# A change to a kernel

A Trainium2 kernel in raw Bass. Each change is traced through the code before it is run; then its result is given, and at the end why.

## The inputs

The reference program's inputs, by name, type and shape:

~~~text
L0_attn_a_x: float32 [8, 256, 128]
L0_attn_a_in_proj_w: float32 [4, 512, 128]
L0_attn_a_conv_w: float32 [4, 256, 4]
L0_attn_a_conv_b: float32 [4, 256]
L0_attn_a_x_proj_w: float32 [4, 40, 256]
L0_attn_a_dt_proj_w: float32 [4, 256, 8]
L0_attn_a_dt_proj_b: float32 [4, 256]
L0_attn_a_A_log: float32 [4, 256, 16]
L0_attn_a_D: float32 [4, 256]
L0_attn_a_out_proj_w: float32 [4, 128, 256]
L0_attn_b_w_qkv: float32 [384, 128]
L0_attn_b_b_qkv: float32 [384]
L0_attn_b_w_proj: float32 [128, 128]
L0_attn_b_b_proj: float32 [128]
L0_attn_b_pos_independent: float32 [32, 2]
L0_ffn_w_gate: float32 [352, 128]
L0_ffn_w_up: float32 [352, 128]
L0_ffn_w_down: float32 [128, 352]
~~~

## The kernel

This version passes the check below. Parts that the changes do not touch are left out, as marked.

~~~python
from contextlib import ExitStack
import numpy as np
import concourse.bass as bass
from concourse import mybir
P = 128
F32 = mybir.dt.float32
BF16 = mybir.dt.bfloat16
U32 = mybir.dt.uint32
ALU = mybir.AluOpType
ACT = mybir.ActivationFunctionType
AX = mybir.AxisListType.X
BATCH, SEQ, DIM = 8, 256, 128
TOKENS = BATCH * SEQ
TILES = TOKENS // P
DEPTH, STATE, CONV, RANK = 4, 16, 4, 8
INNER = 2 * DIM
HALVES = INNER // P
BANK = 512
# ... lines 19 to 22 left out
FK = [P, P, FFN - 2 * P]
# ... lines 24 to 30 left out
HEADS, HD = 16, 8
STRIPS = 4
HGROUPS = HEADS // STRIPS
STRIP = P // STRIPS
# ... lines 35 to 47 left out
    def wait(self, eng, step, turn=0):
# ... lines 49 to 52 left out
class Core:
    def __init__(self, nc, ctx):
# ... lines 55 to 63 left out
        self.one = self.sb("one", [P, 1])
# ... lines 65 to 67 left out
        self.ring = ctx.enter_context(nc.psum_tensor("ring", [P, 4 * BANK], F32))
        self.acc = ctx.enter_context(nc.psum_tensor("acc", [P, 4 * BANK], F32))
    def sb(self, name, shape, dt=F32, ctx=None):
        return (ctx or self.ctx).enter_context(self.nc.sbuf_tensor(name, shape, dt))
    def sem(self, name):
        return self.ctx.enter_context(self.nc.semaphore(name))
# ... lines 74 to 77 left out
        self.core = core
# ... lines 79 to 95 left out
    def scalar(self, a):
        nc, c = self.core.nc, self.core
        self.dve.wait(a, "moments")
        nc.scalar.activation(c.lnvar[:, :], c.meanvar[:, :, 1], ACT.Ln, bias=c.eps[:, :]).then_inc(self.act.sem, 1)
        self.act.wait(a, "log")
        nc.scalar.activation(c.rstd[:, :], c.lnvar[:, :], ACT.Exp, scale=-0.5).then_inc(self.act.sem, 1)
PAIRS = BATCH // 2
PT = 2 * SEQ
NPAIR = DEPTH * PAIRS
SUBS = 16
SG = 4
NSUB = NPAIR * SUBS
HALF = P // 2
CHAN = CONV + 2 + STATE
CB, DSKIP, ALOG = CONV, CONV + 1, CONV + 2
XP_COLS = 64
C_ROW, B_ROW = 16, 32
DECAYS, HIDS, PRODS = 4, 5, 3
HSUMS = SUBS // 2
class Ring:
    def __init__(self, core, banks, s_u, s_delta):
        self.banks, self.s_u, self.s_delta = banks, s_u, s_delta
        self.s_full = core.sem("ring_bank_filled")
        self.s_act, self.s_dve = core.sem("ring_bank_read_by_scalar"), core.sem("ring_bank_read_by_vector")
        self.order, self.nth, self.reader = [], {}, {}
        for n in range(-1, NPAIR + 1):
            self.plan(n)
        act = dve = 0
        for kind, n in self.order:
# ... lines 125 to 148 left out
    def bank(self, kind, n):
        at = self.nth[kind, n] % 2
        return self.banks[:, at * BANK:(at + 1) * BANK]
    def wait_free(self, t, kind, n):
        at = self.nth[kind, n] - 2
# ... lines 154 to 164 left out
def mamba_stage(core, x, w_xi, w_z, w_xp, w_dt, w_out, chan, ident_in, c_rows, diag_rows, w_ffn, norm):
    nc, ident = core.nc, core.ident
    inj = core.acc[:, :].rearrange("p (b n) -> p b n", b=2)
    y = core.ring[:, 0:2 * BANK]
    core.minus_step = core.sb("minus_step", [P, 1])
    with ExitStack() as stage:
        def sb(name, shape, dt=F32):
            return core.sb(name, shape, dt, stage)
        cur = sb("cur", [P, BATCH, SEQ])
        xpad = sb("xpad", [P, HALVES, 2, SEQ + CONV - 1])
        ident_pair = sb("ident_pair", [P, HALF])
        wxi = sb("wxi", [P, 2, INNER])
        diag_cw = sb("diag_cw", [P, 2, HALVES, CONV, HALF])
        wz = sb("wz", [P, 2, INNER])
        wx = sb("wx", [P, 2, HALVES, XP_COLS])
        wd = sb("wd", [P, 2, INNER])
        diag_d = sb("diag_d", [P, 2, HALVES, HALF])
        wo = sb("wo", [P, 2, HALVES, DIM])
        ch = sb("ch", [P, 2, HALVES, CHAN])
        a_exp = sb("a_exp", [P, HALVES, STATE])
        a_neg = sb("a_neg", [P, 2, HALVES, STATE])
        u = sb("u", [P, 2, HALVES, PT])
        gate = sb("gate", [P, 2, HALVES, PT])
        delta = sb("delta", [P, 2, HALVES, PT])
        soft = sb("soft", [P, 2, HALVES, SEQ])
        du = sb("du", [P, HALVES, 2, SEQ])
        du_t = sb("du_t", [P, 2, 2, 2 * INNER])
        b_t = sb("b_t", [P, 2, SG * 4, SG])
        b_diag = sb("b_diag", [P, 2, 4, HALF * SG])
        bc = sb("bc", [P, 2, SEQ])
        c_rep = sb("c_rep", [P, SG, SG, PT])
        decay = sb("decay", [P, DECAYS, SG, SEQ])
        hid = sb("hid", [P, HIDS, SG, SEQ])
        prod = sb("prod", [P, PRODS, HALVES, SG, SEQ])
        yg = sb("yg", [P, HALVES, PT])
        zeros = sb("zeros", [P, HALF * SG])
        spare = prod[:, 1:3].rearrange("p a h s n -> p (a h s n)")
        places = iter(range(3))
        def place(name, shape):
            if shape[-1] != WCOLS or name == "deq":
                return sb(f"ffn_{name}", shape)
            at = next(places) * WCOLS
            return spare[:, at:at + WCOLS] if len(shape) == 2 else spare[:, at:at + WCOLS].unsqueeze(1)
        core.stage = "ffn_weights"
        ffn_weights = Weights(core, place, core.stage, w_ffn)
        sem = core.sem
        s_const, s_set, s_mask = sem("ident_loaded"), sem("pads_set"), sem("mask_set")
        s_x = [sem(f"x{p}_loaded") for p in range(PAIRS)]
        s_w, s_wxi, s_chan = sem("weights_loaded"), sem("in_proj_loaded"), sem("channels_loaded")
# ... lines 214 to 217 left out
        s_crep = [sem(f"c{g}_spread") for g in range(SG)]
# ... lines 219 to 221 left out
        s_diag0, s_diag1 = sem("first_diagonals"), sem("second_diagonals")
        s_zero, s_diag_rows = sem("zeros_set"), sem("diagonal_rows_stored")
        s_rows0 = [sem(f"diagonal_rows{i}_zeroed") for i in range(2)]
# ... lines 225 to 227 left out
        ring = Ring(core, core.ring[:, 2 * BANK:4 * BANK], s_u, s_delta)
        x_t = x.rearrange("b (c p) d -> p (b c) d", p=P)
        W_LOADS = 6
        def seqs(p):
            return slice(2 * p, 2 * p + 2)
        def tiles(p):
            return slice(4 * p, 4 * p + 4)
# ... lines 235 to 242 left out
        with nc.Block(no_gpsimd_drain=True) as block:
            @block.sync
            def _(sp):
                def weights(la):
# ... lines 247 to 250 left out
                    for e in range(2):
                        sp.dma_start(wd[e * HALF:e * HALF + RANK + 1, b, :], w_dt[la]).then_inc(s_w, 16)
                    sp.dma_start(wz[:, b, :], w_z[la]).then_inc(s_w, 16)
                    sp.dma_start(wo[:, b, :, :], w_out[la]).then_inc(s_w, 32)
                def c_store(n):
                    ring.wait_read(sp, "xp", n)
                    for e in range(2):
                        at = e * HALF + C_ROW
                        for q in range(2):
                            dst = c_rows[n % 2, :, e, :].rearrange("s (j q r) -> s q j r", j=2, q=2)[:, q]
                            sp.dma_start(dst, in_time(bc[at:at + STATE, n % 2, :])[:, :, q]).then_inc(s_scr, 16)
                def c_landed(n):
                    sp.wait_ge(s_scr, 64 * (n + 1))
                def c_spread(n, g):
                    if n:
                        sp.wait_ge(s_prod, (n - 1) * SUBS + 4 * g + 4)
                    rows = c_rows[n % 2, g * SG:(g + 1) * SG].rearrange("s e t -> s (e t)")
                    sp.dma_start(c_rep[:, g, :, :], rows.unsqueeze(0).broadcast_to([P, SG, PT])).then_inc(s_crep[g], 16)
                def b_store(n):
                    if n >= NPAIR:
                        return
                    ring.wait_read(sp, "bt1", n)
                    if n < 2:
                        sp.wait_ge(s_rows0[n], 16)
                    else:
                        for half in s_bd:
                            sp.wait_ge(half, 16 * (2 * n - 3))
                    z = diag_rows[n % 2]
                    (row, _), (block, _), (one, _) = z.ap
                    for j in range(2):
                        dst = bass.AP(z.tensor, z.offset + j * HALF * row, [[row + SG * one, HALF], [block, SG * 4], [one, SG]])
                        sp.dma_start(dst, b_t[j * HALF:(j + 1) * HALF, n % 2, :, :]).then_inc(s_diag_rows, 16)
                def diagonals(G):
                    if G >= NPAIR * SG:
                        return
                    n, g = G // SG, G % SG
                    sp.wait_ge(s_diag_rows, 32 * (n + 1))
                    need(sp, s_inj, 4 * (G - 1))
                    sp.dma_start(b_diag[:, G % 2], diag_rows[n % 2, :, 4 * g:4 * g + 4, :]).then_inc(s_bd[G % 2], 16)
                def zero_rows(i):
                    sp.wait_ge(s_zero, 1)
                    sp.dma_start(diag_rows[i], zeros[:, :].unsqueeze(1).broadcast_to([P, SG * 4, HALF * SG])).then_inc(s_rows0[i], 16)
                sp.dma_start(core.resid[:, tiles(0), :], x_t[:, tiles(0), :]).then_inc(s_x[0], 16)
                sp.dma_start(ident[:, :], ident_in).then_inc(s_const, 16)
                weights(0)
                sp.dma_start(core.resid[:, tiles(1), :], x_t[:, tiles(1), :]).then_inc(s_x[1], 16)
                for p in range(2, PAIRS):
                    sp.dma_start(core.resid[:, tiles(p), :], x_t[:, tiles(p), :]).then_inc(s_x[p], 16)
                ffn_weights.load(sp)
                zero_rows(0)
                c_store(0)
                c_landed(0)
                c_spread(0, 0)
                b_store(0)
                c_spread(0, 1)
# ... lines 306 to 308 left out
                for n in range(NPAIR):
# ... lines 310 to 314 left out
                    for g in range(1, SG):
# ... lines 316 to 324 left out
            @block.tensor
            def _(t):
                def first_turn(p):
                    t.wait_ge(s_norm, p + 1)
                    for i in range(4):
                        last = nc.tensor.transpose(core.acc[:, p * BANK + i * P:p * BANK + (i + 1) * P], core.normed[:, 4 * p + i, :], ident[:, :])
                    last.then_inc(s_turn, 1)
                def second_xi():
                    t.wait_ge(s_cur1, PAIRS - 1)
                    for h in range(HALVES):
                        nc.tensor.matmul(core.acc[:, (2 + h) * BANK:(3 + h) * BANK], wxi[:, 0, h * P:(h + 1) * P], cur[:, seqs(1), :],
# ... lines 336 to 346 left out
                def conv(n, taps):
# ... lines 348 to 355 left out
                    for k in taps:
                        for i in range(2):
                            rows = slice(i * HALF, (i + 1) * HALF)
                            out, done = (y[:, i * BANK:(i + 1) * BANK], s_conv1) if n == 1 else (ring.bank(f"conv{i}", n), ring.s_full)
                            for h in range(HALVES):
                                last = nc.tensor.matmul(out[h * HALF:(h + 1) * HALF, :], diag_cw[rows, lay(n) % 2, h, k, :],
                                                        xpad[rows, h, :, k:k + SEQ], start=(k == 0), stop=(k == CONV - 1))
# ... lines 363 to 370 left out
                def xp(n):
# ... lines 372 to 375 left out
                    for h in range(HALVES):
                        for e in range(2):
                            last = nc.tensor.matmul(out[e * HALF:(e + 1) * HALF, 0:SEQ], wx[:, lay(n) % 2, h, :],
                                                    u[:, n % 2, h, e * SEQ:(e + 1) * SEQ], start=(h == 0), stop=(h == HALVES - 1))
                    last.then_inc(ring.s_full, 1)
                def bt(n):
                    for e in range(2):
                        ring.wait_free(t, f"bt{e}", n)
                        ring.wait_read(t, "xp", n)
                        at = slice(e * HALF + B_ROW, e * HALF + B_ROW + STATE)
# ... lines 386 to 389 left out
                def dt(n):
# ... lines 391 to 393 left out
                    for h in range(HALVES):
                        for e in range(2):
                            at = slice(e * HALF, e * HALF + RANK + 1)
# ... lines 397 to 400 left out
                def dut(n, e):
# ... lines 402 to 404 left out
                    for q in range(2):
                        for h in range(HALVES):
                            at = q * INNER + h * P
# ... lines 408 to 426 left out
                def inject(K):
                    if K >= NSUB:
                        return
                    n, (g, h, e) = K // SUBS, sub(K % SUBS)
                    need(t, s_scan, K - 1)
                    if K % SUBS in (0, 2):
                        ring.wait_read(t, f"dut{e}", n)
                    if K == 0:
                        t.wait_ge(s_diag0, 1)
                    elif K == 4:
                        t.wait_ge(s_diag1, 1)
                    elif K % 4 == 0:
                        t.wait_ge(s_bd[K // 4 % 2], K // 8 * 16)
                    if K == 1:
                        t.wait_ge(s_xpad1, 2)
                    for q in range(2):
                        for j in range(2):
                            rows = slice(j * HALF, (j + 1) * HALF)
                            at = j * BANK + q * HALF * SG
                            for m in range(2):
                                chans = q * INNER + h * P + m * HALF
                                last = nc.tensor.matmul(inj[m * HALF:(m + 1) * HALF, K % 2, at:at + HALF * SG],
                                                        du_t[rows, n % 2, e, chans:chans + HALF], b_diag[rows, K // 4 % 2, e * 2 + q, :],
                                                        start=True, stop=True)
                    last.then_inc(s_inj, 1)
                def skip(n):
                    need(t, s_gated, n)
                    if n == 0:
                        t.wait_ge(s_u, 4)
                    t.wait_ge(s_diag, lay(n) + 1)
                    ring.wait_read(t, "conv1", n)
                    for i in range(2):
                        rows = slice(i * HALF, (i + 1) * HALF)
                        for h in range(HALVES):
                            last = nc.tensor.matmul(y[h * HALF:(h + 1) * HALF, i * BANK:(i + 1) * BANK], diag_d[rows, lay(n) % 2, h, :],
                                                    u[rows, n % 2, h, :], start=True, stop=False, skip_group_check=True)
                    last.then_inc(s_skip, 1)
                def add_states(H, parts=range(2)):
                    e = H % 2
                    for part in parts:
                        if part == 0:
                            t.wait_ge(s_prod, 2 * H + 2)
                        for s in (2 * part, 2 * part + 1):
                            for i in range(2):
                                rows = slice(i * HALF, (i + 1) * HALF)
                                at = slice(i * BANK + e * SEQ, i * BANK + (e + 1) * SEQ)
                                for h in range(HALVES):
                                    last = nc.tensor.matmul(y[h * HALF:(h + 1) * HALF, at], ident[rows, rows], prod[rows, H % PRODS, h, s, :],
                                                            start=False, stop=(H % HSUMS >= HSUMS - 2 and s == SG - 1), skip_group_check=True)
                        if part:
                            last.then_inc(s_sum, 1)
# ... lines 478 to 493 left out
                for n in range(NPAIR):
                    more, H = n + 1 < NPAIR, n * HSUMS
                    for k in range(SUBS):
# ... lines 497 to 499 left out
                        if k == 0 and n:
                            add_states(H - 2)
                        if k == 1 and n:
                            add_states(H - 1, [0])
# ... lines 504 to 507 left out
                        if k == 3 and n:
                            add_states(H - 1, [1])
                        if k == 4:
                            if more:
                                dt(n + 1)
                            skip(n)
                            add_states(H, [0])
                        if k == 5:
                            add_states(H, [1])
                            add_states(H + 1, [0])
                        if k == 6:
                            add_states(H + 1, [1])
                            add_states(H + 2, [0])
                        if k == 7:
                            add_states(H + 2, [1])
                        if k == 8 and n:
                            out(n - 1)
                        if k == 8 and n == 0:
                            z(0, 0)
                            z(0, 1)
                        if k == 9 and more:
                            z(n + 1, 0)
                            z(n + 1, 1)
                        if not more and k in (9, 10, 11):
                            turn_weights(k - 9)
                        if k == 10:
                            add_states(H + 3)
                        if k == 11:
                            if more:
                                dut(n + 1, 0)
                                dut(n + 1, 1)
                            add_states(H + 4, [0])
                        if k == 12:
                            if n + 2 < NPAIR:
                                xi(n + 2, 0)
                                xi(n + 2, 1)
                            add_states(H + 4, [1])
                        if k == 13:
                            add_states(H + 5)
                        if k in (14, 15) and n + 2 < NPAIR:
                            conv(n + 2, range(2 * (k - 14), 2 * (k - 13)))
                        if k == 15 and not more:
                            add_states(H + 6)
                add_states(NPAIR * HSUMS - 1)
                out(NPAIR - 1)
            @block.scalar
            def _(a):
# ... lines 555 to 559 left out
                def first_copy():
                    a.wait_ge(s_turn, 1)
                    src = core.acc[:, 0:BANK].rearrange("p (b t) -> p b t", b=2)
# ... lines 563 to 579 left out
                def silu_u(n):
                    for h in range(HALVES):
# ... lines 582 to 588 left out
                        src = y[:, h * BANK:(h + 1) * BANK] if n == 1 else ring.bank(f"conv{h}", n)
# ... lines 590 to 592 left out
                    nc.scalar.activation(gate[:, n % 2], gate[:, n % 2], ACT.Silu).then_inc(s_gate, 1)
                def read_weights(m):
                    kind = ("gate", "up", "down")[m]
                    ring.wait_filled(a, kind, NPAIR - 1)
                    ffn_weights.scalar(a, m, ring.bank(kind, NPAIR - 1)).then_inc(ring.s_act, 1)
                def read_xp(n):
                    if n >= 2:
                        a.wait_ge(s_scr, 64 * (n - 1))
                    ring.wait_filled(a, "xp", n)
                    src = ring.bank("xp", n)[:, 0:SEQ].rearrange("p (j q r) -> p j q r", j=2, q=2)
                    nc.scalar.activation(in_time(bc[:, n % 2, :]), src, ACT.Identity, bias=ident_pair[:, RANK:RANK + 1]).then_inc(ring.s_act, 1)
                def read_bt(n):
                    if n >= 2:
                        a.wait_ge(s_diag_rows, 32 * (n - 1))
                    for e in range(2):
                        ring.wait_filled(a, f"bt{e}", n)
                        dst = b_t[:, n % 2].rearrange("p (g a) s -> p g a s", g=SG)[:, :, 2 * e:2 * e + 2, :].rearrange("p g q s -> p q g s")
                        src = ring.bank(f"bt{e}", n)[:, 0:2 * STATE].rearrange("p (q g s) -> p q g s", q=2, s=SG)
                        nc.scalar.activation(dst, src, ACT.Copy).then_inc(ring.s_act, 1)
                def magnitude(n, e):
                    ring.wait_filled(a, f"dt{e}", n)
                    need(a, s_delta, 2 * n - 1 + e)
                    src = ring.bank(f"dt{e}", n).rearrange("p (h t) -> p h t", h=HALVES)
                    nc.scalar.activation(soft[:, e], src, ACT.Abs).then_inc(s_abs, 1)
                def softplus_exp(n):
                    a.wait_ge(s_abs, 2 * n + 2)
                    nc.scalar.activation(soft[:, :, :, :], soft[:, :, :, :], ACT.Exp, scale=-1.0).then_inc(s_exp, 2)
                def softplus_log(n):
                    a.wait_ge(s_exp, 2 * n + 2)
                    nc.scalar.activation(soft[:, :, :, :], soft[:, :, :, :], ACT.Ln, bias=core.one[:, :]).then_inc(s_log, 2)
                def first_softplus(e):
# ... lines 624 to 627 left out
                    nc.scalar.activation(soft[:, e], soft[:, e], ACT.Ln, bias=core.one[:, :]).then_inc(s_log, 1)
# ... lines 629 to 638 left out
                def read_dut(n, e):
                    need(a, s_inj, (n - 1) * SUBS)
                    ring.wait_filled(a, f"dut{e}", n)
                    nc.scalar.activation(du_t[:, n % 2, e, :], ring.bank(f"dut{e}", n), ACT.Copy).then_inc(ring.s_act, 1)
                def decays(K):
                    if K >= NSUB:
                        return
                    n, (g, h, e) = K // SUBS, sub(K % SUBS)
                    if K % SUBS in (0, 2):
                        a.wait_ge(s_delta, 2 * n + e + 1)
                    if K % SUBS == 0:
                        a.wait_ge(s_aneg, lay(n) + 1)
                    need(a, s_scan, K - DECAYS + 1)
                    for s in range(SG):
                        at = g * SG + s
                        last = nc.scalar.activation(decay[:, K % DECAYS, s, 1:], delta[:, n % 2, h, e * SEQ + 1:(e + 1) * SEQ], ACT.Exp,
# ... lines 655 to 668 left out
                a.wait_ge(s_mask, 1)
# ... lines 670 to 721 left out
            @block.vector
            def _(v):
                nc.vector.memset(core.eps[:, :], LN_EPS).then_inc(s_set, 1)
                nc.vector.memset(core.one[:, :], 1.0).then_inc(s_set, 1)
# ... lines 726 to 737 left out
                def first_norm(p):
                    v.wait_ge(s_mom, p + 1)
                    v.wait_ge(s_rstd, p + 1)
                    for i in range(4 * p, 4 * p + 4):
                        last = nc.vector.tensor_scalar(core.normed[:, i, :], core.resid[:, i, :], core.meanvar[:, i, 0:1],
                                                       core.rstd[:, i:i + 1], ALU.subtract, ALU.mult)
                    last.then_inc(s_norm, 1)
                def first_copy(p):
                    v.wait_ge(s_turn, p + 1)
                    src = core.acc[:, p * BANK:(p + 1) * BANK].rearrange("p (b t) -> p b t", b=2)
                    nc.vector.tensor_copy(cur[:, seqs(p), :], src).then_inc(s_cur1, 1)
                def first_diagonals():
                    v.wait_ge(s_mask, 1)
                    ring.wait_read(v, "bt1", 0)
                    shape = [P, 4, HALF, SG]
                    dst = b_diag[:, 0].rearrange("p a (r s) -> p a r s", s=SG)
                    one = ident_pair[:, :].unsqueeze(1).unsqueeze(3).broadcast_to(shape)
                    nc.vector.tensor_tensor(dst, one, b_t[:, 0, 0:4, :].unsqueeze(2).broadcast_to(shape), ALU.mult).then_inc(s_diag0, 1)
                def softplus(n, e):
                    v.wait_ge(s_log, 2 * n + e + 1)
                    src = ring.bank(f"dt{e}", n).rearrange("p (h t) -> p h t", h=HALVES)
                    nc.vector.scalar_tensor_tensor(delta[:, n % 2, :, e * SEQ:(e + 1) * SEQ], src, 0.0, soft[:, e], ALU.max,
                                                   ALU.add).then_inc(s_delta, 1)
                def first_times_u(e):
                    v.wait_ge(s_delta, e + 1)
                    ring.wait_read(v, "conv1", 0)
                    left, right = (m[:, 0, :, e * SEQ:(e + 1) * SEQ].rearrange("p h (j q r) -> p h q j r", j=2, q=2) for m in (delta, u))
                    dst = du[:, :, e, :].rearrange("p h (q j r) -> p h q j r", q=2, j=2)
                    for h in range(HALVES):
                        last = nc.vector.tensor_tensor(dst[:, h], left[:, h], right[:, h], ALU.mult)
                    last.then_inc(s_du, 1)
                def second_pad():
                    ring.wait_filled(v, "conv1", 0)
                    for h in range(HALVES):
                        v.wait_ge(s_xi1, h + 1)
                        src = core.acc[:, (2 + h) * BANK:(3 + h) * BANK].rearrange("p (b t) -> p b t", b=2)
                        nc.vector.tensor_copy(xpad[:, h, :, CONV - 1:], src).then_inc(s_xpad1, 1)
                def scans(K):
                    v.wait_ge(s_inj, K + 1)
                    v.wait_ge(s_dec, K + 1)
                    need(v, s_prod, K - HIDS + 1)
                    rows = inj[:, K % 2, :].rearrange("p (t s) -> p s t", s=SG)
                    for s in range(SG):
                        last = nc.vector.tensor_tensor_scan(hid[:, K % HIDS, s, :], decay[:, K % DECAYS, s, :], rows[:, s, :], 0.0,
                                                            ALU.mult, ALU.add)
# ... lines 783 to 785 left out
                    v.wait_ge(s_gate, n + 1)
                    if n:
                        ring.wait_filled(v, "out", n - 1)
                    nc.vector.tensor_tensor(yg[:, :, :].rearrange("p h t -> p (h t)"), y, gate[:, n % 2].rearrange("p h t -> p (h t)"),
                                            ALU.mult).then_inc(s_gated, 1)
                def add_out(n):
                    ring.wait_filled(v, "out", n)
                    at = core.resid[:, tiles(n % PAIRS), :].rearrange("p t d -> p (t d)")
                    nc.vector.tensor_tensor(at, at, ring.bank("out", n), ALU.add).then_inc(ring.s_dve, 1)
                first_stats(0)
                first_norm(0)
                v.wait_ge(s_const, 16)
                nc.vector.tensor_tensor(ident_pair[:, :], ident[:, 0:HALF], ident[:, HALF:P], ALU.add).then_inc(s_mask, 1)
                first_stats(1)
                first_norm(1)
                first_stats(2)
                first_stats(3)
                first_copy(1)
                first_norm(2)
                first_norm(3)
                ffn_weights.vector_scales(v)
                first_copy(2)
                first_copy(3)
                ffn_weights.quant.vector_exponent(v, 0)
                first_diagonals()
                softplus(0, 0)
# ... lines 812 to 816 left out
                for n in range(NPAIR):
                    for k in range(SUBS):
                        K = n * SUBS + k
                        scans(K)
# ... lines 821 to 834 left out
            @block.gpsimd
            def _(p):
                def layer_weights(la):
                    b = la % 2
                    p.wait_ge(s_chan, 16 * (la + 1))
                    p.wait_ge(s_mask, 1)
                    one = ident_pair[:, :].unsqueeze(1).unsqueeze(1).broadcast_to([P, HALVES, CONV, HALF])
                    taps = ch[:, b, :, 0:CONV].unsqueeze(3).broadcast_to([P, HALVES, CONV, HALF])
                    nc.gpsimd.tensor_tensor(diag_cw[:, b], one, taps, ALU.mult).then_inc(s_taps, 1)
                    for h in range(HALVES):
                        last = nc.gpsimd.tensor_scalar(diag_d[:, b, h, :], ident_pair[:, :], ch[:, b, h, DSKIP:DSKIP + 1], None, ALU.mult)
                    last.then_inc(s_diag, 1)
                def second_diagonals():
                    p.wait_ge(s_mask, 1)
                    ring.wait_read(p, "bt1", 0)
                    shape = [P, 4, HALF, SG]
                    dst = b_diag[:, 1].rearrange("p a (r s) -> p a r s", s=SG)
                    one = ident_pair[:, :].unsqueeze(1).unsqueeze(3).broadcast_to(shape)
                    nc.gpsimd.tensor_tensor(dst, one, b_t[:, 0, 4:8, :].unsqueeze(2).broadcast_to(shape), ALU.mult).then_inc(s_diag1, 1)
                def times_u(n):
                    ring.wait_read(p, "dt1", n)
                    ring.wait_read(p, "conv1", n)
                    ring.wait_filled(p, "dut1", n - 1)
                    by_q = "p h (e j q r) -> p (h e) q j r"
                    left, right = (m[:, n % 2].rearrange(by_q, e=2, j=2, q=2) for m in (delta, u))
                    dst = du[:, :, :, :].rearrange("p h e (q j r) -> p (h e) q j r", q=2, j=2)
                    for q in range(2):
                        last = nc.gpsimd.tensor_tensor(dst[:, :, q], left[:, :, q], right[:, :, q], ALU.mult)
                    last.then_inc(s_du, 2)
                def products(K):
                    n, (g, h, e) = K // SUBS, sub(K % SUBS)
                    p.wait_ge(s_scan, K + 1)
                    if K == 2:
                        p.wait_ge(ffn_weights.quant.s_dequant, 1)
                    if K % 4 == 0:
                        p.wait_ge(s_crep[g], 16 * (n + 1))
                    if K % 2 == 0:
                        need(p, s_sum, K // 2 - PRODS + 1)
                    at = slice(e * SEQ, (e + 1) * SEQ)
                    nc.gpsimd.tensor_tensor(prod[:, K // 2 % PRODS, h], hid[:, K % HIDS, :, :], c_rep[:, g, :, at], ALU.mult).then_inc(s_prod, 1)
                nc.gpsimd.memset(zeros[:, :], 0.0).then_inc(s_zero, 1)
# ... lines 876 to 889 left out
class Norm:
    def __init__(self, core, tag):
        self.core = core
        self.offset = core.sb(f"{tag}_offset", [P, TILES])
        self.s_stats, self.s_mom, self.s_log, self.s_rstd, self.s_off, self.s_norm = (
            core.sem(f"{tag}_{n}") for n in ("stats", "moments", "logvar", "rstd", "offset", "normed"))
    def tiles(self, c):
        return slice(c * CH_TILES, (c + 1) * CH_TILES)
    def vector_moments(self, v, c):
        nc, core = self.core.nc, self.core
# ... lines 900 to 907 left out
        nc, core, at = self.core.nc, self.core, self.tiles(c)
# ... lines 909 to 913 left out
        nc, core = self.core.nc, self.core
# ... lines 915 to 920 left out
    def vector_offset(self, v, c):
        core, at = self.core, self.tiles(c)
        v.wait_ge(self.s_mom, c + 1)
        v.wait_ge(self.s_rstd, c + 1)
        core.nc.vector.scalar_tensor_tensor(self.offset[:, at], core.meanvar[:, at, 0], -1.0, core.rstd[:, at], ALU.mult,
                                            ALU.mult).then_inc(self.s_off, 1)
    def scalar_normalise(self, a, c):
        nc, core = self.core.nc, self.core
        a.wait_ge(self.s_rstd, c + 1)
        a.wait_ge(self.s_off, c + 1)
        for i in range(c * CH_TILES, (c + 1) * CH_TILES):
            last = nc.scalar.activation(core.normed[:, i, :], core.resid[:, i, :], ACT.Identity, bias=self.offset[:, i:i + 1],
                                        scale=core.rstd[:, i:i + 1])
        last.then_inc(self.s_norm, 1)
class Rounder:
    def __init__(self, core, sb, tag, blocks, depth=2):
        self.core, self.blocks, self.depth = core, blocks, depth
# ... lines 938 to 950 left out
    def spread(self, ap):
        return ap.unsqueeze(2).broadcast_to([P, self.blocks, BLK])
# ... lines 953 to 980 left out
    def vector_round(self, v, c):
# ... lines 982 to 984 left out
        nc.vector.scalar_tensor_tensor(value, step, HALF_STEP, value, ALU.add, ALU.add).then_inc(self.s_round.sem, 1)
        self.s_round.wait(v, "shifted", c)
        nc.vector.scalar_tensor_tensor(value, value, HALF_STEP, step, ALU.subtract, ALU.subtract).then_inc(self.s_round.sem, 1)
    def pool_dequant(self, p, dst, c):
        i = c % self.depth
        self.s_round.wait(p, "rounded", c)
        self.core.nc.gpsimd.tensor_tensor(dst, self.blocked(self.value[:, i, :]), self.spread(self.scale[:, i, :]),
# ... lines 992 to 994 left out
        self.core, self.norm = core, norm
# ... lines 996 to 1008 left out
class Weights:
    def __init__(self, core, sb, tag, w_ffn):
        self.core, self.w_ffn = core, w_ffn
# ... lines 1012 to 1026 left out
    def tensor(self, t, m, bank):
# ... lines 1028 to 1030 left out
        for j in range(FTILES):
            at = (m * FTILES + j) * P
            rows, cols = (P, P) if m < 2 else (FK[j], FK[j])
            last = nc.tensor.transpose(bank[0:rows, j * P:(j + 1) * P], deq[:, at:at + cols], ident[:, :])
        return last
    def scalar(self, a, m, bank):
        nc, core = self.core.nc, self.core
# ... lines 1038 to 1042 left out
def ffn_stage(core, tag, norm, inputs=None, attention=None, out=None):
    nc, ring, acc, ident = core.nc, core.ring, core.acc, core.ident
    core.stage = tag
    with ExitStack() as stage:
        def sb(name, shape, dt=F32):
            return core.sb(f"{tag}_{name}", shape, dt, stage)
# ... lines 1049 to 1059 left out
        def bank(t, n):
            return t[:, n * BANK:(n + 1) * BANK]
# ... lines 1062 to 1066 left out
        with nc.Block(no_gpsimd_drain=True) as block:
            @block.sync
            def _(sp):
                if attention:
                    attention.load(sp)
                if out is not None:
                    to = out.rearrange("b (c p) d -> p (b c) d", p=P)
                    ends = [2, 4, 6, 7, 8]
                    for i, (first, end) in enumerate(zip([0] + ends, ends)):
                        sp.wait_ge(s_add, end)
                        at = slice(2 * first, 2 * end)
                        sp.dma_start(to[:, at, :], core.resid[:, at, :]).then_inc(s_out, 16)
                    sp.wait_ge(s_out, 16 * len(ends))
            @block.vector
            def _(v):
# ... lines 1082 to 1090 left out
                def add(k):
                    v.wait_ge(s_down, k + 1)
                    at = resid_flat[:, k * 2 * P:(k + 1) * 2 * P]
                    nc.vector.tensor_tensor(at, at, down_bank[k % 2], ALU.add).then_inc(s_add, 1)
# ... lines 1095 to 1108 left out
                for k in range(HSTEPS + 3):
# ... lines 1110 to 1123 left out
                    if k >= 5:
                        add(k - 5)
# ... lines 1126 to 1131 left out
                for k in range(HSTEPS - 2, HSTEPS):
                    add(k)
# ... lines 1134 to 1138 left out
            @block.gpsimd
# ... lines 1140 to 1164 left out
            @block.tensor
# ... lines 1166 to 1223 left out
            @block.scalar
# ... lines 1225 to 1280 left out
class Banks:
    def __init__(self, core):
        ring, acc = core.ring, core.acc
        self.space = {"s0": ring[:, 0:2 * BANK], "s1": ring[:, 2 * BANK:4 * BANK], "t0": acc[:, 0:BANK], "t1": acc[:, BANK:2 * BANK],
                      "v": acc[:, 2 * BANK:3 * BANK], "a": acc[:, 3 * BANK:4 * BANK]}
# ... lines 1286 to 1288 left out
        self.at = {}
        self.use("t0", "x", 0), self.use("v", "v", 0)
        for kind, name in (("q0", "s1"), ("q1", "s0"), ("q2", "t0"), ("k2", "t1"), ("q3", "s1")):
# ... lines 1292 to 1298 left out
        self.at[kind, n] = (name, self.uses[name])
# ... lines 1300 to 1316 left out
    per, at = 2 * GROUPS // CHUNKS, []
# ... lines 1318 to 1334 left out
        for kind, when in (("x", 4), ("q", 6), ("k", 8)):
# ... lines 1336 to 1340 left out
class AttentionTiles:
    LOADS = 7 + 4 * STRIPS
    def __init__(self, core, w_qkv, w_p, b_qk, b_v, b_p, pos_q, pos_k, w_strip, b_strip, mask_in):
# ... lines 1344 to 1353 left out
        self.core, self.banks, self.norm = core, Banks(core), Norm(core, "att")
        self.s_load = core.sem("att_loaded")
        self.plain = [(self.wqkv[:, :, :], w_qkv), (self.wstrip[:, :, :, :], w_strip), (self.wp[:, :], w_p), (self.bqk[:, :], b_qk),
                      (self.bv[:, :], b_v.unsqueeze(0).broadcast_to([P, DIM])),
                      (self.bp[:, :], b_p.unsqueeze(0).broadcast_to([P, DIM])), (self.mask[:, :], mask_in)]
        assert len(self.plain) + 4 * STRIPS == self.LOADS
    def load(self, sp):
        for dst, src in self.plain:
            sp.dma_start(dst, src).then_inc(self.s_load, 16)
        for a in range(2):
            for j in range(STRIPS):
                count = self.pos[a].shape[1]
                rows = slice(j * STRIP + HD, j * STRIP + HD + count)
                src = self.pos[a][j].unsqueeze(1).broadcast_to([count, CHUNKS, HGROUPS * CH])
                sp.dma_start(self.qk[rows, a].rearrange("p c g b n -> p c (g b n)"), src).then_inc(self.s_load, 16)
# ... lines 1369 to 1380 left out
    def tensor_strips(self, t, g):
        nc, banks = self.core.nc, self.banks
        banks.wait_read(t, "x", 0)
        for a in range(2):
# ... lines 1385 to 1387 left out
            at = a * BANK if g != 2 else 0
            last = nc.tensor.matmul(banks.bank(kind, 0)[:, at:at + BANK], self.wstrip[:, a, g, :], self.xT[:, :], start=True, stop=True)
            if a == 1 or g == 2:
                banks.fill(last, kind, 0)
    def vector_strips(self, v, g):
        nc, banks, qk = self.core.nc, self.banks, self.qk
        for a in range(2) if g == 2 else (slice(0, 2),):
# ... lines 1395 to 1398 left out
            banks.read(nc.vector.tensor_tensor(at, at, src, ALU.add), kind, 0)
def attention_stage(core, tiles, x):
    nc, ident = core.nc, core.ident
    qk, xT, banks, norm = tiles.qk, tiles.xT, tiles.banks, tiles.norm
    with ExitStack() as stage:
        def sb(name, shape, dt=F32):
            return core.sb(f"att_{name}", shape, dt, stage)
# ... lines 1406 to 1410 left out
        probs = sb("probs", [P, 3, STRIPS, BANK])
# ... lines 1412 to 1420 left out
        per = 2 * GROUPS // CHUNKS
        def chunk(c):
            return slice(c * CH_TILES, (c + 1) * CH_TILES)
# ... lines 1424 to 1428 left out
        def strip(j):
            return slice(j * STRIP, j * STRIP + MAX_ROW + 1)
# ... lines 1431 to 1434 left out
        with nc.Block(no_gpsimd_drain=True) as block:
            @block.sync
            def _(sp):
                for c in range(1, CHUNKS):
                    for a, kind in enumerate("qk"):
                        banks.wait_read(sp, kind, c)
                        for j in range(STRIPS):
                            dst = qk[j * STRIP:j * STRIP + HD, a, c].rearrange("p g b n -> p g (b n)")
                            sp.dma_start(dst, dense[j * STRIP:(j + 1) * STRIP, a, :]).then_inc(s_strip, 16)
            @block.tensor
            def _(t):
# ... lines 1446 to 1509 left out
                def mix(g):
# ... lines 1511 to 1516 left out
                    for c in range(2):
                        for j in range(STRIPS):
                            rows = slice(j * STRIP, j * STRIP + HD + 1)
                            v = vals[:, 2 * b + c, hg * STRIPS + j, :]
                            pT = probs[:, g % 3, j, :]
                            if c == 0:
                                nc.tensor.matmul(om[rows, 0:SEQ], v, pT[:, 0:SEQ], start=True, stop=False, skip_group_check=True)
                            else:
                                last = nc.tensor.matmul(om[rows, P:SEQ], v, pT[:, SEQ:SPAN], start=False, stop=True, skip_group_check=True)
# ... lines 1526 to 1571 left out
            @block.vector
            def _(v):
                def values(c):
                    banks.wait_filled(v, "v", c)
                    dst = vals[:, chunk(c), :, 0:HD]
                    src = banks.bank("v", c).rearrange("p (t h d) -> p t h d", t=CH_TILES, d=HD)
                    bias = tiles.bv[:, :].rearrange("p (h d) -> p h d", d=HD).unsqueeze(1).broadcast_to([P, CH_TILES, HEADS, HD])
                    banks.read(nc.vector.tensor_tensor(dst, src, bias, ALU.add), "v", c)
                def peaks(u):
                    b, hg, js = where(u)
                    g, at = u // 2, slice(js[0] * STRIP + MAX_ROW, js[1] * STRIP + MAX_ROW + 1, STRIP)
# ... lines 1583 to 1588 left out
                def add_row(g):
# ... lines 1590 to 1592 left out
                    banks.read(nc.vector.tensor_tensor(q, q, banks.bank("peak", g)[:, 0:SEQ], ALU.add), "peak", g)
                def normalise_heads(g):
# ... lines 1595 to 1601 left out
                    dst = ctx[:, b % 2, :, hg * STRIP:(hg + 1) * STRIP].rearrange("p c (j d) -> p c j d", d=HD)
                    scale = inv[:, g % 2].unsqueeze(3).broadcast_to([P, 2, STRIPS, HD])
                    banks.read(nc.vector.tensor_tensor(dst, src[:, :, :, 0:HD], scale, ALU.mult), "turn", g)
                def add_out(b):
# ... lines 1606 to 1608 left out
                    banks.read(nc.vector.tensor_tensor(at, at, banks.bank("proj", b)[:, 0:SEQ], ALU.add), "proj", b)
# ... lines 1610 to 1643 left out
            @block.gpsimd
            def _(p):
# ... lines 1646 to 1652 left out
                def out_bias(c):
                    p.wait_ge(norm.s_norm, c + 1)
                    at = core.resid[:, chunk(c), :]
                    nc.gpsimd.tensor_tensor(at, at, tiles.bp[:, :].unsqueeze(1).broadcast_to([P, CH_TILES, DIM]), ALU.add).then_inc(s_bias, 1)
# ... lines 1657 to 1660 left out
                nc.gpsimd.tensor_copy(mask_b[:, :, :], tiles.mask[:, :].unsqueeze(1).broadcast_to([P, 2, P])).then_inc(s_maskb, 1)
# ... lines 1662 to 1671 left out
            @block.scalar
# ... lines 1673 to 1716 left out
                        if kind == "x":
                            copy_x(n)
                        if kind == "q":
                            add_bias(0, n)
                        if kind == "k":
                            add_bias(1, n)
                        if kind == "ctx":
                            copy_context(n)
def build(nc, x, w_xi, w_z, w_xp, w_dt, w_out, chan, ident_in, w_ffn, w_qkv, w_p, b_qk, b_v, b_p, pos_q, pos_k, w_strip, b_strip, mask_in, out):
    with ExitStack() as ctx:
        core = Core(nc, ctx)
        c_rows = nc.dram_tensor("c_rows", (2, STATE, 2, SEQ), F32, kind="Internal").ap()
        diag_rows = nc.dram_tensor("diag_rows", (2, P, SG * 4, HALF * SG), F32, kind="Internal").ap()
        norm = Norm(core, "ffn1")
        mamba_stage(core, x, w_xi, w_z, w_xp, w_dt, w_out, chan, ident_in, c_rows, diag_rows, w_ffn, norm)
        tiles = AttentionTiles(core, w_qkv, w_p, b_qk, b_v, b_p, pos_q, pos_k, w_strip, b_strip, mask_in)
        ffn_stage(core, "ffn1", norm, attention=tiles)
        core.stage = "ffn2"
        inputs = Inputs(core, lambda name, shape: core.sb(f"ffn2_{name}", shape), Norm(core, "ffn2"))
        attention_stage(core, tiles, inputs)
        ffn_stage(core, "ffn2", inputs.norm, inputs, out=out)
def mamba_arrays(in_w, conv_w, conv_b, xp_w, dt_w, dt_b, a_log, d_skip, out_w):
    f = np.float32
    w_in = in_w.transpose(0, 2, 1)
    w_xi = np.ascontiguousarray(w_in[:, :, 0:INNER])
    w_z = np.ascontiguousarray(w_in[:, :, INNER:])
    def turned(m):
        return m.reshape(DEPTH, HALVES, 2, HALF, -1).transpose(0, 2, 1, 3, 4).reshape(DEPTH, INNER, -1)
    xp = turned(xp_w.transpose(0, 2, 1)).reshape(DEPTH, 2, P, RANK + 2 * STATE).transpose(0, 2, 1, 3)
    w_xp = np.zeros((DEPTH, P, HALVES, XP_COLS), f)
# ... lines 1747 to 1754 left out
def ffn_array(w_gate, w_up, w_down):
    w = np.zeros((P, WCOLS), np.float32)
# ... lines 1757 to 1761 left out
def attention_arrays(w_qkv, b_qkv, w_proj, b_proj, pos_independent):
# ... lines 1763 to 1771 left out
    at = np.arange(SEQ)[None, :] * freqs[:active, None].astype(np.float32).astype(np.float64)
    pairs = pos_independent.reshape(HEADS // 2, HD)
    pos = np.zeros((2, STRIPS, STRIP - HD, HGROUPS, SEQ), np.float32)
# ... lines 1775 to 1786 left out
    pos = np.ascontiguousarray(np.broadcast_to(pos[..., None, :], (*pos.shape[:-1], CH_BATCH, SEQ))).reshape(2, STRIPS, STRIP - HD, -1)
    w_strip = np.zeros((2, HGROUPS, STRIPS, STRIP, DIM), np.float32)
    b_strip = np.zeros((2, STRIPS, HD, HGROUPS, CH), np.float32)
# ... lines 1790 to 1802 left out
def kernel(**inputs):
# ... lines 1804 to 1813 left out
    aps = {n: nc.dram_tensor(f"in_{n}", v.shape, mybir.dt.from_np(v.dtype), kind="ExternalInput").ap() for n, v in arrays.items()}
    out = nc.dram_tensor("out", (BATCH, SEQ, DIM), F32, kind="ExternalOutput").ap()
# ... lines 1816 to 1818 left out
~~~

## The check

Each version is built for the chip and then run in the instruction-level simulator with its race detector on. The run must end, and the outputs must be finite and agree with the reference within bounds. A version can fail by a data race, a semaphore race, a deadlock, NaN or inf, wrong values, a read of memory that it has not written, or a refusal by the build. The simulator fills memory that was never written with NaN and refuses most reads of bytes that still belong to an earlier tile.

## Change 1, to the kernel above

~~~diff
--- before.py
+++ after.py
@@ -106,6 +106,7 @@
 SG = 4
 NSUB = NPAIR * SUBS
 HALF = P // 2
+QUART = P // 4
 CHAN = CONV + 2 + STATE
 CB, DSKIP, ALOG = CONV, CONV + 1, CONV + 2
 XP_COLS = 64
@@ -190,14 +191,15 @@
         du = sb("du", [P, HALVES, 2, SEQ])
         du_t = sb("du_t", [P, 2, 2, 2 * INNER])
         b_t = sb("b_t", [P, 2, SG * 4, SG])
-        b_diag = sb("b_diag", [P, 2, 4, HALF * SG])
+        b_diag = sb("b_diag", [P, 2, 4, QUART * SG])
         bc = sb("bc", [P, 2, SEQ])
         c_rep = sb("c_rep", [P, SG, SG, PT])
         decay = sb("decay", [P, DECAYS, SG, SEQ])
         hid = sb("hid", [P, HIDS, SG, SEQ])
         prod = sb("prod", [P, PRODS, HALVES, SG, SEQ])
         yg = sb("yg", [P, HALVES, PT])
-        zeros = sb("zeros", [P, HALF * SG])
+        zeros = sb("zeros", [P, QUART * SG])
+        ident_quart = sb("ident_quart", [P, QUART])
         spare = prod[:, 1:3].rearrange("p a h s n -> p (a h s n)")
         places = iter(range(3))
         def place(name, shape):
@@ -277,19 +279,19 @@
                             sp.wait_ge(half, 16 * (2 * n - 3))
                     z = diag_rows[n % 2]
                     (row, _), (block, _), (one, _) = z.ap
-                    for j in range(2):
-                        dst = bass.AP(z.tensor, z.offset + j * HALF * row, [[row + SG * one, HALF], [block, SG * 4], [one, SG]])
-                        sp.dma_start(dst, b_t[j * HALF:(j + 1) * HALF, n % 2, :, :]).then_inc(s_diag_rows, 16)
+                    for j in range(4):
+                        dst = bass.AP(z.tensor, z.offset + j * QUART * row, [[row + SG * one, QUART], [block, SG * 4], [one, SG]])
+                        sp.dma_start(dst, b_t[j * QUART:(j + 1) * QUART, n % 2, :, :]).then_inc(s_diag_rows, 16)
                 def diagonals(G):
                     if G >= NPAIR * SG:
                         return
                     n, g = G // SG, G % SG
-                    sp.wait_ge(s_diag_rows, 32 * (n + 1))
+                    sp.wait_ge(s_diag_rows, 64 * (n + 1))
                     need(sp, s_inj, 4 * (G - 1))
                     sp.dma_start(b_diag[:, G % 2], diag_rows[n % 2, :, 4 * g:4 * g + 4, :]).then_inc(s_bd[G % 2], 16)
                 def zero_rows(i):
                     sp.wait_ge(s_zero, 1)
-                    sp.dma_start(diag_rows[i], zeros[:, :].unsqueeze(1).broadcast_to([P, SG * 4, HALF * SG])).then_inc(s_rows0[i], 16)
+                    sp.dma_start(diag_rows[i], zeros[:, :].unsqueeze(1).broadcast_to([P, SG * 4, QUART * SG])).then_inc(s_rows0[i], 16)
                 sp.dma_start(core.resid[:, tiles(0), :], x_t[:, tiles(0), :]).then_inc(s_x[0], 16)
                 sp.dma_start(ident[:, :], ident_in).then_inc(s_const, 16)
                 weights(0)
@@ -440,14 +442,12 @@
                     if K == 1:
                         t.wait_ge(s_xpad1, 2)
                     for q in range(2):
-                        for j in range(2):
-                            rows = slice(j * HALF, (j + 1) * HALF)
-                            at = j * BANK + q * HALF * SG
-                            for m in range(2):
-                                chans = q * INNER + h * P + m * HALF
-                                last = nc.tensor.matmul(inj[m * HALF:(m + 1) * HALF, K % 2, at:at + HALF * SG],
-                                                        du_t[rows, n % 2, e, chans:chans + HALF], b_diag[rows, K // 4 % 2, e * 2 + q, :],
-                                                        start=True, stop=True)
+                        for j in (0, 2, 1, 3):
+                            rows = slice(j * QUART, (j + 1) * QUART)
+                            at = j // 2 * BANK + q * HALF * SG + j % 2 * QUART * SG
+                            chans = q * INNER + h * P
+                            last = nc.tensor.matmul(inj[:, K % 2, at:at + QUART * SG], du_t[rows, n % 2, e, chans:chans + P],
+                                                    b_diag[rows, K // 4 % 2, e * 2 + q, :], start=True, stop=True)
                     last.then_inc(s_inj, 1)
                 def skip(n):
                     need(t, s_gated, n)
@@ -603,7 +603,7 @@
                     nc.scalar.activation(in_time(bc[:, n % 2, :]), src, ACT.Identity, bias=ident_pair[:, RANK:RANK + 1]).then_inc(ring.s_act, 1)
                 def read_bt(n):
                     if n >= 2:
-                        a.wait_ge(s_diag_rows, 32 * (n - 1))
+                        a.wait_ge(s_diag_rows, 64 * (n - 1))
                     for e in range(2):
                         ring.wait_filled(a, f"bt{e}", n)
                         dst = b_t[:, n % 2].rearrange("p (g a) s -> p g a s", g=SG)[:, :, 2 * e:2 * e + 2, :].rearrange("p g q s -> p q g s")
@@ -747,11 +747,11 @@
                     src = core.acc[:, p * BANK:(p + 1) * BANK].rearrange("p (b t) -> p b t", b=2)
                     nc.vector.tensor_copy(cur[:, seqs(p), :], src).then_inc(s_cur1, 1)
                 def first_diagonals():
-                    v.wait_ge(s_mask, 1)
+                    v.wait_ge(s_mask, 2)
                     ring.wait_read(v, "bt1", 0)
-                    shape = [P, 4, HALF, SG]
+                    shape = [P, 4, QUART, SG]
                     dst = b_diag[:, 0].rearrange("p a (r s) -> p a r s", s=SG)
-                    one = ident_pair[:, :].unsqueeze(1).unsqueeze(3).broadcast_to(shape)
+                    one = ident_quart[:, :].unsqueeze(1).unsqueeze(3).broadcast_to(shape)
                     nc.vector.tensor_tensor(dst, one, b_t[:, 0, 0:4, :].unsqueeze(2).broadcast_to(shape), ALU.mult).then_inc(s_diag0, 1)
                 def softplus(n, e):
                     v.wait_ge(s_log, 2 * n + e + 1)
@@ -796,6 +796,8 @@
                 first_norm(0)
                 v.wait_ge(s_const, 16)
                 nc.vector.tensor_tensor(ident_pair[:, :], ident[:, 0:HALF], ident[:, HALF:P], ALU.add).then_inc(s_mask, 1)
+                v.wait_ge(s_mask, 1)
+                nc.vector.tensor_tensor(ident_quart[:, :], ident_pair[:, 0:QUART], ident_pair[:, QUART:HALF], ALU.add).then_inc(s_mask, 1)
                 first_stats(1)
                 first_norm(1)
                 first_stats(2)
@@ -845,11 +847,11 @@
                         last = nc.gpsimd.tensor_scalar(diag_d[:, b, h, :], ident_pair[:, :], ch[:, b, h, DSKIP:DSKIP + 1], None, ALU.mult)
                     last.then_inc(s_diag, 1)
                 def second_diagonals():
-                    p.wait_ge(s_mask, 1)
+                    p.wait_ge(s_mask, 2)
                     ring.wait_read(p, "bt1", 0)
-                    shape = [P, 4, HALF, SG]
+                    shape = [P, 4, QUART, SG]
                     dst = b_diag[:, 1].rearrange("p a (r s) -> p a r s", s=SG)
-                    one = ident_pair[:, :].unsqueeze(1).unsqueeze(3).broadcast_to(shape)
+                    one = ident_quart[:, :].unsqueeze(1).unsqueeze(3).broadcast_to(shape)
                     nc.gpsimd.tensor_tensor(dst, one, b_t[:, 0, 4:8, :].unsqueeze(2).broadcast_to(shape), ALU.mult).then_inc(s_diag1, 1)
                 def times_u(n):
                     ring.wait_read(p, "dt1", n)
@@ -1726,7 +1728,7 @@
     with ExitStack() as ctx:
         core = Core(nc, ctx)
         c_rows = nc.dram_tensor("c_rows", (2, STATE, 2, SEQ), F32, kind="Internal").ap()
-        diag_rows = nc.dram_tensor("diag_rows", (2, P, SG * 4, HALF * SG), F32, kind="Internal").ap()
+        diag_rows = nc.dram_tensor("diag_rows", (2, P, SG * 4, QUART * SG), F32, kind="Internal").ap()
         norm = Norm(core, "ffn1")
         mamba_stage(core, x, w_xi, w_z, w_xp, w_dt, w_out, chan, ident_in, c_rows, diag_rows, w_ffn, norm)
         tiles = AttentionTiles(core, w_qkv, w_p, b_qk, b_v, b_p, pos_q, pos_k, w_strip, b_strip, mask_in)
~~~

### Trace

1. The diff, hunk by hunk.
- `QUART` = 32 is added.
- `b_diag` and `zeros` shrink from 256 to 128 columns; `ident_quart` [128, 32] is new.
- `b_store`: four DMAs of 32 rows into `diag_rows` instead of two of 64, each adding 16 to `s_diag_rows`. `diagonals` waits for `64 * (n + 1)`; `zero_rows` broadcasts 128 columns.
- `inject`: eight matmuls with 32 contraction rows and 128 output partitions into `inj`, in order `j in (0, 2, 1, 3)`, replacing eight with 64 rows and 64 output partitions.
- `read_bt` waits for `64 * (n - 1)`.
- `first_diagonals` and `second_diagonals` wait for `s_mask` 2 and use `ident_quart`.
- VectorE builds `ident_quart`, with a second increment of `s_mask`.
- `diag_rows` becomes (2, 128, 16, 128).

2. `ident_quart` and `s_mask`. `ident_pair[p, c]` is 1 where c = p mod 64. Adding columns 0:32 and 32:64 gives 1 where c = p mod 32. The line `v.wait_ge(s_mask, 1)` stands before the read of `ident_pair` on the same engine. Both inputs start at partition 0, fp32 in SBUF, legal for `tensor_tensor`. Can `s_mask >= 1` in `layer_weights` or on ScalarE be met by the wrong increment? The second increment sits behind the wait for the first, so 1 always means `ident_pair` is written, and 2 means `ident_quart` is written. Both readers of `ident_quart` wait for 2. Closed by `v.wait_ge(s_mask, 2)` and `p.wait_ge(s_mask, 2)`.

3. `b_store` addressing. Strides of `diag_rows[n % 2]`: `row` = 16·128 = 2048, `block` = 128, `one` = 1. For DMA j, local row r goes to partition row 32j + r, at column 4r + s of each block. The last is r = 31, s = 3: column 127, inside the 128. For j = 3 the last element is at 96·2048 + 31·2052 + 15·128 + 3 = 262143, the final element of 128·2048. The remaining bytes come from `zero_rows`, whose shape [128, 16, 128] covers the slot, and `sp.wait_ge(s_rows0[n], 16)` precedes the first store. The layout equals that of `first_diagonals`: `b_diag[p, a, r*4+s]` is `b_t[p, a, s]` where r = p mod 32.

4. `s_diag_rows` counts. Each `b_store(n)` now adds 64. n = 0 gives 64, and `diagonals(G)` with n = 0 waits for 64. n = 7 gives 512 against `64 * 8`. n = 15 gives 1024 against `64 * 16`. `read_bt(2)` overwrites `b_t[:, 0]` and waits for 64, the store of n = 0. `read_bt(15)` waits for 896, the stores through n = 13. Every printed wait on this semaphore doubled with the increments. Whether a `b_store(n + 1)` can be in flight at such a wait depends on lines 306 to 324, which are left out; the diff does not move those calls.

5. Values in `inj`. `scans` reads `inj[:, K % 2, :]` as `(t s)`, 256 steps of 4. Old placement: row r of half j at column 512j + 256q + 4r + s. New: a row in quarter j with local r has old half j // 2 and old row 32(j % 2) + r, so column 512(j // 2) + 256q + 128(j % 2) + 4r + s. That is exactly `at + 4r + s`. Output partition c takes `du_t` column `chans + c`, as the two `m` halves did. For q = 1, h = 1, `chans` = 384 and the slice ends at 512 = `2 * INNER`. All 1024 columns are written on all 128 partitions. Each matmul has `start=True, stop=True`, so clearing the bank's written-bits loses no partial sum. The arithmetic is unchanged.

6. Operand legality. The rows start at 0, 64, 32 and 96 for both `du_t` and `b_diag`. The Trainium skill, "TensorE: Matmul & The Clock Gate", allows tile positions at 0, 32, 64 and 96 when they match the operands' start partitions, and says that 32-row slices in distinct row groups run concurrently. Output starts at partition 0, 128 fp32 columns, inside one bank. No rule stated there forbids these operands.

7. PSUM banks of the row tiles. `inj` splits `acc` into two slots of 1024 columns: banks 0 and 1 for even K, banks 2 and 3 for odd K. For K = 0 the issue order is:
- q = 0: j = 0 at 0 (bank 0, rows 0:32), j = 2 at 512 (bank 1, rows 64:96), j = 1 at 128 (bank 0, rows 32:64), j = 3 at 640 (bank 1, rows 96:128).
- q = 1: j = 0 at 256 (bank 0), j = 2 at 768 (bank 1), j = 1 at 384 (bank 0), j = 3 at 896 (bank 1).

Before the change, row tile j wrote bank j only: within `inject`, bank 0 saw only rows 0:64 and bank 1 only rows 64:128, and the `m` split used different column tiles on disjoint partitions. Now bank 0 is written by row tiles 0 and 32, and bank 1 by row tiles 64 and 96, each on all four quadrants.

Is anything keeping row tile 0 and row tile 32 apart in bank 0? The Trainium skill, "PSUM — Partial Sum Buffer", states that different row tiles may not access one bank at the same time and that software must synchronise them. It adds that disjoint columns of one bank and quadrant still collide, and that two such TensorE writes raise the collision error at four or more columns. The loop holds no wait and no increment between the eight matmuls; the only increment is `last.then_inc(s_inj, 1)`. The order (0, 2, 1, 3) puts one matmul between the pair. Matmuls start and end in program order, but distinct row tiles start about 4 ns apart while each streams 128 columns, so j = 1 can begin while j = 0 still writes. One intervening matmul on a third row tile is no ordering. This is an unordered pair of writes to one bank: a PSUM bank conflict, first at K = 0, and on each K through 255.

8. Waits removed or kept in `inject`. The removed block held no waits. `need(t, s_scan, K - 1)` still frees the slot, and `s_diag0`, `s_diag1` and `s_bd` still guard `b_diag`. `s_inj` still rises once per K on the last matmul, which completes last, so `scans` and `diagonals` see the counts as before.

9. Space. `b_diag` drops by 4096 bytes a partition, `zeros` by 512, and `ident_quart` adds 128; the total falls.

10. Weighing. Addressing, semaphore counts, the new mask and the values all close on printed lines. The one fault that follows from the printed code is step 7: row tiles 0 and 32 sharing bank 0, and 64 and 96 sharing bank 1, with only queue order between them. It arises in the first `inject`, on every schedule. The Trainium skill does not say whether a detector counts the interposed matmul as ordering, which leaves some chance of a pass; a refusal at build of this pattern or of the tile at row 96 is a lesser possibility. The forecast is a data race in the form of a PSUM bank conflict.

Verdict before the run: it fails with a data race (chance of passing: 27 in 100).

### Result

The version failed with a data race.

~~~text
PsumBankConflict: PSUM bank conflict (core 0): PE WRITE(acc) and the earlier PE WRITE(acc) both use PSUM bank 4, partitions 0-31, and nothing orders them: the earlier instruction is PE instruction #53 and engine PE is only synchronized with PE instructions through #52. PSUM collision: two Tensor Engine matmuls from different row tiles (stationary operands at SBUF partitions 0 and 32, tiling mode 32x128) write the same PSUM bank quadrant (partitions 0-127 and 0-127) without ordering. The PE array runs different row tiles of one tiling mode concurrently; on trn2 this is NRT error 1004 (PSUM_COLLISION) at 4 or more fp32 columns per matmul and silently wrong sums at 1-2 columns.
Prior Instruction I-691 :  PE Matmult wait:S[first_diagonals]>=1 out=[dt.float32@acc_set:[[2048, 128], [1, 128]]] in=[dt.float32@b_diag_set:[[1024, 32], [1, 128]], dt.float32@du_t_set:[[2048, 32], [1, 128]]] start_tensor_calc=True stop_tensor_calc=True tile_size=(32, 128) tile_position=(0, 0) 
Current Instruction I-693 :  PE Matmult out=[dt.float32@acc_set+128:[[2048, 128], [1, 128]]] in=[dt.float32@b_diag_set+32768:[[1024, 32], [1, 128]], dt.float32@du_t_set+65536:[[2048, 32], [1, 128]]] start_tensor_calc=True stop_tensor_calc=True tile_size=(32, 128) tile_position=(32, 0) 
~~~

## Trying a fix

Step 7 found it: bank 4 is the first bank of `acc`, and I-691 (`j = 0`, column 0) and I-693 (`j = 1`, column 128) are row tiles 0 and 32. The repair must wait on a PE increment, or use an explicit drain, between those tiles; two banks cannot hold four apart.

~~~diff
--- before.py
+++ after.py
@@ -224,4 +224,5 @@
         s_diag0, s_diag1 = sem("first_diagonals"), sem("second_diagonals")
         s_zero, s_diag_rows = sem("zeros_set"), sem("diagonal_rows_stored")
+        s_even_quarts = sem("even_quarters_injected")
         s_rows0 = [sem(f"diagonal_rows{i}_zeroed") for i in range(2)]
         s_bd = [sem(f"b_diagonal{i}") for i in range(2)]
@@ -442,11 +443,15 @@
                     if K == 1:
                         t.wait_ge(s_xpad1, 2)
-                    for q in range(2):
-                        for j in (0, 2, 1, 3):
-                            rows = slice(j * QUART, (j + 1) * QUART)
-                            at = j // 2 * BANK + q * HALF * SG + j % 2 * QUART * SG
-                            chans = q * INNER + h * P
-                            last = nc.tensor.matmul(inj[:, K % 2, at:at + QUART * SG], du_t[rows, n % 2, e, chans:chans + P],
-                                                    b_diag[rows, K // 4 % 2, e * 2 + q, :], start=True, stop=True)
+                    for odd in range(2):
+                        if odd:
+                            last.then_inc(s_even_quarts, 1)
+                            t.wait_ge(s_even_quarts, K + 1)
+                        for q in range(2):
+                            for j in (odd, odd + 2):
+                                rows = slice(j * QUART, (j + 1) * QUART)
+                                at = j // 2 * BANK + q * HALF * SG + j % 2 * QUART * SG
+                                chans = q * INNER + h * P
+                                last = nc.tensor.matmul(inj[:, K % 2, at:at + QUART * SG], du_t[rows, n % 2, e, chans:chans + P],
+                                                        b_diag[rows, K // 4 % 2, e * 2 + q, :], start=True, stop=True)
                     last.then_inc(s_inj, 1)
                 def skip(n):
~~~

Row tiles 0 and 64 now finish both `q` before 32 and 96 start, so at any time each bank has one row tile. The wait for `K + 1` meets exactly the increments made so far; slot reuse stays ordered through `s_scan`. `s_inj` still rises once per K. The new risks are one more semaphore and a fault in the later DMAs that the early stop hid; both look small. Chance of passing: 88 in 100.

The patched version passed the check.

The run confirms the cure and that no hidden fault followed; the patched version was not run on a chip. All 32-row tiles stay, but within one `inject` at most two of the four can now overlap. "The repair must wait on a PE increment, or use an explicit drain," holds only while the four 32-row tiles of one tiling mode stay and a slot has two banks. Four tiles could each own a bank of `acc` only if `inject(K)` waited for scan K - 1 and `scans` read the columns where they would then lie, losing the overlap of `inject` with `scans` (not run).

## Why change 1 failed

The rule that decides the case is in the Trainium skill, "PSUM — Partial Sum Buffer": TensorE writes from different row tiles of one tiling mode must not meet in one bank and quadrant, even at disjoint columns, and software must order them. On a chip these 128-column matmuls would be harmed where they overlap (not run).

Before the change, `at = j * BANK + q * HALF * SG` gave each row tile its own bank, and the `m` loop used column tiles on disjoint partitions.

The trace in hindsight. Step 7 decided it, and it holds. Its bank 0 counts from the start of `acc`.

The results settle the doubts of step 10: the interposed matmul does not count as ordering, and the build accepted the tiles, row 96 included. The conflict between rows 64 and 96, and those at later K, were never reported on their own, since the first run stopped at the first pair and the patch orders them all. Step 4 rested on left-out lines for the `b_store` calls, and step 3 on an unprinted `zero_rows` call for the second slot. The patched version keeps those parts of the change and ran to the end with values within bounds, which supports steps 3 to 5.

To carry over. When a change alters the row tiles of matmuls or where they write, list for each PSUM bank and quadrant which stationary start partitions write it. Two row tiles of one tiling mode in one bank and quadrant need a wait or an explicit drain between them, or separate banks or quadrants, since disjoint columns and interleaved issue order do not keep them apart.
